# A change to a kernel

A Trainium2 kernel in raw Bass. Each change is traced through the code before it is run; then its result is given, and at the end why.

## The kernel

This version passes the check below. Parts that the changes do not touch are left out, as marked.

~~~python
from contextlib import ExitStack
import concourse.bass as bass
from concourse import mybir
F32 = mybir.dt.float32
BF16 = mybir.dt.bfloat16
ALU = mybir.AluOpType
ACT = mybir.ActivationFunctionType
AX = mybir.AxisListType
B = 16
T = 114
NP = 36
C = 256
KT = C // 128
PK = 768 // 128
GB = 4
G = B // GB
GT = GB * T
NH, HD = 16, 16
HQ = 4
NQ = NH // HQ
E = 8
# ... lines 22 to 30 left out
ROW = C + E
# ... lines 32 to 34 left out
RCOLS = RAT[-1]
def early_fusion(nc: bass.Bass, patches, h_base, tok_w, wkv, wq, bkv, bq, wproj, bproj, mask4, ident,
                 w1, b1, w2, b2, wr, br, route_consts, tssa_w, temp, head_of, head_to, out_w, out_b,
                 conv_col, conv_mask, conv_b, gamma, beta, lin_w, lin_b, ffn_w, ffn_bias, out):
    with ExitStack() as ctx:
        def sb(name, shape, dt=F32):
            return ctx.enter_context(nc.sbuf_tensor(name, shape, dt))
        def sem(name):
            return ctx.enter_context(nc.semaphore(name))
        bank = [ctx.enter_context(nc.psum_tensor(f"bank{i}", [128, 512], F32)) for i in range(8)]
        x_rows = nc.dram_tensor("x_rows", (B * T + 128, ROW), F32, kind="Internal").ap()
        h_rows = nc.dram_tensor("h_rows", (B * T + 128, C), F32, kind="Internal").ap()
        H = sb("h", [T, B, C])
        ID = sb("identity", [128, 128])
        EP = sb("eps", [128, 1])
        ONE = sb("ones_row", [1, 128])
        XN = sb("x_normed", [T, GB, C])
        XT = sb("x_normed_T", [128, KT, GT])
        ST = sb("ln_stats", [T, B, 6])
        MV = sb("ln_mean_var", [T, B, 2])
        SD = sb("ln_std", [T, B])
        RS = sb("ln_rstd", [T, B])
# ... lines 57 to 60 left out
        def finish_norm(stage):
            stats_made, std_made, aggregated = (sem(f"{stage}_{n}") for n in ("stats", "std", "aggr"))
            def on_vector(dve):
                for b in range(B):
                    ins = dve.bn_aggr(MV[:, b, :], ST[:, b, :])
# ... lines 66 to 80 left out
                def _(sp):
                    sp.dma_start(TW[:], tok_w).then_inc(tok_w_loaded, 16)
                    sp.dma_start(H[:], h_base).then_inc(h_loaded, 16)
                    sp.dma_start(ID[:], ident).then_inc(consts_loaded, 16)
                    sp.dma_start(PT[:], patches[0]).then_inc(patches_loaded, 16)
                    with sp.Fori(1, G) as g:
                        sp.wait_ge(tok_in_psum, g * 2)
                        sp.dma_start(PT[:], patches[bass.ds(g, 1)].rearrange("a p q k m -> (a p) q k m")).then_inc(patches_loaded, 16)
                @block.tensor
                def _(pe):
                    pe.wait_ge(tok_w_loaded, 16)
                    with pe.Fori(0, G) as g:
                        pe.wait_ge(patches_loaded, g * 16 + 16)
                        for q in range(2):
                            pe.wait_ge(tok_added, g * GB + 2 * q + 1)
                            for k in range(PK):
                                mm = pe.matmul(bank[q][:, 0:C], PT[:, q, k, :], TW[:, k, :], start=k == 0, stop=k == PK - 1)
                            mm.then_inc(tok_in_psum, 1)
# ... lines 99 to 116 left out
        def after(eng, signal, value):
            eng.wait_ge(signal, value)
            eng.sem_inc(waited, 1)
        def normalise(dve, g, xn_ready):
            for j in range(GB):
                b = g * GB + j
                dve.tensor_scalar(XN[:, j, :], H[:, bass.ds(b, 1), :].rearrange("p a c -> p (a c)"),
                                  MV[:, bass.ds(b, 1), 0], RS[:, bass.ds(b, 1)],
                                  ALU.subtract, ALU.mult).then_inc(xn_ready, 1)
        def row(t, b):
            return t[:, bass.ds(b, 1), :].rearrange("p a c -> p (a c)")
        with ExitStack() as p2:
            def psb(name, shape, dt=F32):
                return p2.enter_context(nc.sbuf_tensor(name, shape, dt))
# ... lines 131 to 146 left out
            xn_ready, xnT_in_psum, xnT_ready = sem("a_xn"), sem("a_xnT_psum"), sem("a_xnT")
            kv_in_psum, q_in_psum, kv_made, q_made = sem("kv_psum"), sem("q_psum"), sem("kv_made"), sem("q_made")
            bias_added = sem("bproj_added")
# ... lines 150 to 157 left out
                    def _(sp):
                        for dst, src in ((WKV, wkv), (WQ, wq), (BKV, bkv), (BQ, bq), (WP, wproj), (BP, bproj), (MF, mask4)):
                            sp.dma_start(dst[:], src).then_inc(attn_w_loaded, 16)
                    @block.gpsimd
                    def _(pool):
                        pool.memset(VS[:, :, :, HD:32], 0.0).then_inc(v_frame_set, 1)
                        pool.wait_ge(v_frame_set, 1)
                        pool.memset(VS[:, :, :, HD:HD + 1], 1.0).then_inc(v_frame_set, 1)
                        pool.wait_ge(attn_w_loaded, 16 * n_loads)
                        for g in range(G):
                            pool.wait_ge(xn_ready, g * GB + GB)
                            hs = H[:, g * GB:g * GB + GB, :]
                            pool.tensor_tensor(hs, hs, BP[:].rearrange("p (a c) -> p a c", a=1).to_broadcast([T, GB, C]), ALU.add).then_inc(bias_added, 1)
                        pool.wait_ge(bias_added, G)
                        pool.wait_ge(v_frame_set, 2)
                    @block.scalar
                    def _(act):
                        on_scalar(act)
                        for g in range(G):
                            for k in range(KT):
                                act.wait_ge(xnT_in_psum, g * KT + k + 1)
                                act.activation(XTA[:, k, :, g, :], bank[4 + 2 * (g % 2) + k][:, 0:GT].rearrange("p (b t) -> p b t", t=T), ACT.Copy).then_inc(xnT_ready, 1)
                        act.wait_ge(attn_w_loaded, 16 * n_loads)
                        for c in range(NH):
                            act.wait_ge(kv_in_psum, c + 1)
                            act.activation(KVA[:].rearrange("p g (t c) -> p g t c", c=NH)[:, :, :, c], bank[c % 2][:, 0:GT].rearrange("p (g t) -> p g t", t=T),
                                           ACT.Identity, bias=BKV[:, c:c + 1]).then_inc(kv_made, 1)
                        act.wait_ge(kv_made, NH)
                        act.activation(KV[:], KVA[:, 0, :], ACT.Copy).then_inc(kv_copied, 1)
                        act.wait_ge(kv_copied, 1)
# ... lines 188 to 240 left out
            y_in_psum, yT_ready, yrow_in_psum, y_normed, rd_made = (sem(n) for n in ("y_psum", "yT", "yrow_psum", "y_normed", "rd_made"))
            ynT_in_psum, ynT_ready, proj_in_psum, h_added, st_made = (sem(n) for n in ("ynT_psum", "ynT", "proj_psum", "h_added", "a_stats_made"))
# ... lines 243 to 246 left out
            with nc.Block() as block:
                @block.gpsimd
                def _(pool):
                    with pool.Fori(1, G) as g:
                        after(pool, s_in_psum, g * 16)
                        pool.tensor_copy(Q[:], QA[:, bass.ds(g, 1), :].rearrange("p a n -> p (a n)")).then_inc(q_copied, 1)
                        pool.tensor_copy(KV[:], KVA[:, bass.ds(g, 1), :].rearrange("p a n -> p (a n)")).then_inc(kv_copied, 1)
# ... lines 254 to 287 left out
                def _(dve):
# ... lines 289 to 308 left out
                    def add_to_h(g):
                        for j in range(GB):
# ... lines 311 to 314 left out
                            dve.bn_stats(row(ST, b), row(H, b)).then_inc(st_made, 1)
# ... lines 316 to 330 left out
                    dve.wait_ge(st_made, B)
                @block.tensor
                def _(pe):
# ... lines 334 to 366 left out
                    def apply_probs(g, q, late):
# ... lines 368 to 376 left out
                        mm.then_inc(y_in_psum, 1)
# ... lines 378 to 424 left out
        with ExitStack() as p3:
            def psb(name, shape, dt=F32):
                return p3.enter_context(nc.sbuf_tensor(name, shape, dt))
            XG = psb("moe_rows", [T, B, ROW])
            KEEPB = psb("kept_bf", [T, E, B], BF16)
            W1 = psb("w1", [128, 2, KT, HID])
            W2 = psb("w2", [128, 2, HT, C])
            B1 = psb("b1", [128, 2, HT])
            RC = psb("route_consts", [128, RCOLS])
# ... lines 434 to 566 stand in the diff
                TRI = psb("before", [T, T], BF16)
                ONES = psb("ones_bf", [T, 128], BF16)
                CN = psb("count", [T, E * B])
                INC = psb("count_incl", [T, E * B])
                P1 = psb("place", [T, E * B])
                GE = psb("place_ge", [T, E * B, NBLK + 1], BF16)
# ... lines 573 to 581 left out
                chain, count_in_psum, lane_made, list_in_psum = sem("list_chain"), sem("count_psum"), sem("lane_made"), sem("list_psum")
                with nc.Block() as block:
                    @block.tensor
                    def _(pe):
                        pe.wait_ge(chain, 2)
                        keep = KEEPB[:].rearrange("p e b -> p (e b)")
                        pe.matmul(bank[0][0:T, 0:E * B], TRI[:], keep, start=True, stop=True)
                        pe.matmul(bank[1][:, 0:E * B], ONES[:], keep, start=True, stop=True).then_inc(count_in_psum, 1)
                        for e in range(E):
                            pe.wait_ge(lane_made, e + 1)
                            for b in range(B):
                                mm = pe.matmul(bank[2][:, e * 3 * NBLK:(e + 1) * 3 * NBLK], OL[:, e % 2, b, :],
                                               OH[:, e * B + b].rearrange("p k j -> p (k j)"), start=b == 0, stop=b == B - 1)
                            mm.then_inc(list_in_psum, 1)
                    @block.vector
                    def _(dve):
                        n = [0]
                        def link(ins):
                            n[0] += 1
                            ins.then_inc(chain, 1)
                            dve.wait_ge(chain, n[0])
# ... lines 603 to 628 left out
                        link(dve.tensor_tensor_scan(upto, reset[0:1, 1:1 + E], ahead, 0.0, ALU.mult, ALU.add))
                        link(dve.tensor_tensor(ahead, upto, ahead, ALU.subtract))
                        link(dve.tensor_copy(TB[:], TF[:]))
                        dve.wait_ge(list_in_psum, E)
                        link(dve.tensor_copy(LS[:].rearrange("p e k j -> p (e k j)"), bank[2][:, 0:E * 3 * NBLK]))
                        link(dve.scalar_tensor_tensor(out=IDF[:], in0=LS[:, :, 2, :], scalar=float(T), in1=LS[:, :, 1, :], op0=ALU.mult, op1=ALU.add))
                        link(dve.tensor_scalar(PF[:], LS[:, :, 0, :], negpad, pad, ALU.mult, ALU.add))
                        link(dve.tensor_tensor(IDX[:], IDF[:], PF[:], ALU.add))
            with ExitStack() as p3c:
                def psb(name, shape, dt=F32):
                    return p3c.enter_context(nc.sbuf_tensor(name, shape, dt))
                IF = psb("token_by_block", [128, (E + 1) * NBLK + 1], I32)
                IG = psb("gather_tokens", [128, 1], I32)
                IS = psb("scatter_tokens", [128, 1], I32)
                GX = psb("gathered", [128, ROW])
                GXT = psb("gathered_T", [128, KT, 128])
# ... lines 645 to 653 stand in the diff
                        for s in range(2):
                            e = p * 2 + s
                            tokens = eng.value_load(TB[0:1, bass.ds(e, 1)], min_val=0, max_val=B * T)
                            ahead = eng.value_load(TB[0:1, bass.ds(e + E, 1)], min_val=0, max_val=E * NBLK)
                            with eng.Fori(0, NBLK // RUN) as r:
                                with eng.If(tokens > r * (RUN * 128)):
                                    with eng.Fori(0, RUN) as i:
                                        with eng.If(tokens > r * (RUN * 128) + i * 128):
                                            body(ahead + r * RUN + i, e, s, p)
                with nc.Block() as block:
                    @block.sync
                    def _(sp):
                        with sp.Fori(1, E // 2) as p:
# ... lines 667 to 673 stand in the diff
                        for g in range(G):
                            sp.dma_start(H[:, g * GB:g * GB + GB, :], h_rows[g * GT:g * GT + GT, :].rearrange("(b t) c -> t b c", t=T)).then_inc(h_back[g], 16)
                    @block.gpsimd
                    def _(pool):
                        def gather(made):
                            after(pool, idx_copied, made)
                            pool.indirect_dma_start(GX[:], None, x_rows, bass.IndirectOffsetOnAxis(ap=IG[:], axis=0)).then_inc(gathered, 16)
                        def add_rows(n, made):
                            after(pool, idx_copied, made)
# ... lines 683 to 688 stand in the diff
                        gather(2)
                        def body(u, e, s, p):
                            pool.wait_ge(gathered, u * 16 + 16)
                            pool.wait_ge(xT_in_psum, u + 1)
                            after(pool, weight_copied, u + 1)
                            pool.tensor_copy(IG[:], IF[:, bass.ds(u + 1, 1)]).then_inc(idx_copied, 1)
                            gather(u * 2 + 3)
                            after(pool, scattered, u * 16 + 16)
                            pool.tensor_copy(IS[:], IF[:, bass.ds(u, 1)]).then_inc(idx_copied, 1)
                            add_rows(u + 1, u * 2 + 4)
                        blocks(pool, body)
                    @block.scalar
                    def _(act):
                        act.sem_inc(hid_ready, GB)
                        def move_xT(n):
                            act.wait_ge(xT_in_psum, n + 1)
# ... lines 705 to 711 stand in the diff
                                act.activation(HB[:, i, :], bank[i % 4][:, at:at + 128], ACT.Gelu, bias=B1[:, s, i:i + 1]).then_inc(hid_ready, 1)
                            move_xT(u + 1)
                        blocks(act, body)
                    @block.vector
                    def _(dve):
                        dve.memset(YW[:], 0.0).then_inc(y_scaled, 1)
                        dve.tensor_scalar(IF[:], IDX[:, 0, 0:1].to_broadcast([128, (E + 1) * NBLK + 1]), 0.0, pad, ALU.mult, ALU.add).then_inc(table_made, 1)
                        for e in range(E):
                            ahead = dve.value_load(TB[0:1, E + e:E + e + 1], min_val=0, max_val=(E - 1) * NBLK)
                            dve.wait_ge(table_made, e + 1)
                            dve.tensor_copy(IF[:, bass.ds(ahead, NBLK)], IDX[:, e, :]).then_inc(table_made, 1)
                        def take_weights(n):
                            dve.wait_ge(gathered, n * 16 + 16)
                            dve.tensor_copy(GN[:], GX[:, C:C + E]).then_inc(weight_copied, 1)
                        take_weights(0)
                        dve.wait_ge(weight_copied, 1)
                        dve.tensor_copy(GC[:], GN[:]).then_inc(weight_moved, 1)
                        def body(u, e, s, p):
# ... lines 730 to 738 stand in the diff
                        blocks(dve, body)
                        for g in range(G):
                            dve.wait_ge(h_back[g], 16)
                            for b in range(g * GB, g * GB + GB):
                                dve.bn_stats(ST[:, b, :], H[:, b, :]).then_inc(st_made, 1)
                        dve.wait_ge(st_made, B)
                    @block.tensor
                    def _(pe):
                        pe.sem_inc(y_in_psum, 1)
                        def transpose_rows(n):
                            pe.wait_ge(gathered, n * 16 + 16)
                            for k in range(KT):
                                mm = pe.transpose(bank[4][:, k * 128:k * 128 + 128], GX[:, k * 128:k * 128 + 128], ID[:, :])
# ... lines 752 to 758 stand in the diff
                                at = 128 * (i // 4)
                                for k in range(KT):
                                    mm = pe.matmul(bank[i % 4][:, at:at + 128], W1[:, s, k, i * 128:i * 128 + 128], GXT[:, k, :], start=k == 0, stop=k == KT - 1)
                                mm.then_inc(hid_in_psum, 1)
                            pe.wait_ge(y_scaled, u + 1)
                            for i in range(HT):
                                if i == HT // 2:
                                    transpose_rows(u + 1)
                                pe.wait_ge(hid_ready, u * HT + i + 1 + GB)
                                mm = pe.matmul(bank[5][:, 0:C], HB[:, i, :], W2[:, s, i, :], start=i == 0, stop=i == HT - 1)
                            mm.then_inc(y_in_psum, 1)
                        blocks(pe, body)
        with ExitStack() as p4:
            def psb(name, shape, dt=F32):
                return p4.enter_context(nc.sbuf_tensor(name, shape, dt))
            HB_ = B // 2
# ... lines 775 to 778 left out
            HO = psb("head_of", [128, KT, NH])
# ... lines 780 to 782 left out
            WT = psb("w_T", [128, KT, B, T])
            WSQ = psb("w_sq_T", [128, KT, B, T])
            NS = psb("norm_sq", [128, KT, B])
            RI = psb("head_of_scaled", [128, KT, B, NH])
# ... lines 787 to 790 left out
            PIE = psb("pi_by_channel", [128, KT, B, T])
            PIW = psb("pi_w", [128, KT, B, T])
            PWW = psb("pi_w_sq", [128, 2, KT, GB, T])
            DOT = psb("dots", [128, KT, B])
            SPI = psb("pi_sum", [128, KT, B])
            OT = psb("tssa_out_T", [128, KT, B, T])
            ld = sem("tssa_loaded")
            xn_ready, xnT_in_psum, xnT_ready = sem("t_xn"), sem("t_xnT_psum"), sem("t_xnT")
            w_in_psum, w_ready, chain, norms_made = sem("w_psum"), sem("w_ready"), sem("tssa_chain"), sem("norms_made")
            s_in_psum, s_shifted, pi_exp, pi_made = sem("ts_psum"), sem("ts_shifted"), sem("pi_exp"), sem("pi_made")
            piT_in_psum, piT_ready, pie_in_psum, pie_ready, piw_made = sem("piT_psum"), sem("piT"), sem("pie_psum"), sem("pie"), sem("piw")
            oT_made, o_in_psum, h_added, bias_added, st_made = sem("oT"), sem("to_psum"), sem("t_h_added"), sem("t_bias"), sem("t_stats_made")
            on_vector, on_scalar = finish_norm("ln3")
            def four(t, g):
                return t[:, :, g * GB:g * GB + GB, :]
            with nc.Block() as block:
                @block.sync
                def _(sp):
                    for dst, src in ((AW, tssa_w), (OW, out_w), (OB, out_b), (TM, temp), (HO, head_of), (HTO, head_to)):
                        sp.dma_start(dst[:], src).then_inc(ld, 16)
                @block.gpsimd
                def _(pool):
                    pool.wait_ge(ld, 96)
                    for g in range(G):
                        pool.wait_ge(xn_ready, g * GB + GB)
                        hs = H[:, g * GB:g * GB + GB, :]
                        pool.tensor_tensor(hs, hs, OB[:].rearrange("p (a c) -> p a c", a=1).to_broadcast([T, GB, C]), ALU.add).then_inc(bias_added, 1)
                    for g in range(G):
                        pool.wait_ge(pie_ready, g + 1)
                        pool.tensor_tensor(four(PIW, g), four(PIE, g), four(WT, g), ALU.mult).then_inc(piw_made, 1)
                @block.scalar
                def _(act):
                    on_scalar(act)
                    def project(g):
                        for k in range(KT):
# ... lines 826 to 828 left out
                            ins = act.activation(four(WT, g)[:, k], w, ACT.Copy)
                        ins.then_inc(w_ready, 1)
                    def move_xT(g):
                        for k in range(KT):
                            act.wait_ge(xnT_in_psum, g * KT + k + 1)
                            act.activation(XT4[:, g % 2, k, :], bank[4 + k][:, 0:GT], ACT.Copy).then_inc(xnT_ready, 1)
                    def exp_half(h):
                        act.wait_ge(s_shifted, h + 1)
                        act.activation(PI[:, h * HB_:h * HB_ + HB_, :], SC[:, h * HB_:h * HB_ + HB_, :], ACT.Exp).then_inc(pi_exp, 1)
                    def move_piT(g):
                        act.wait_ge(piT_in_psum, g + 1)
                        act.activation(PIT[:, g * GB:g * GB + GB, :], bank[4 + g % 2][0:NH, 0:GT].rearrange("p (b t) -> p b t", t=T), ACT.Copy).then_inc(piT_ready, 1)
                    def spread(g):
                        act.wait_ge(pie_in_psum, g + 1)
                        for k in range(KT):
                            for j in range(GB):
                                b = g * GB + j
                                ins = act.activation(PIE[:, k, b, :], bank[2 * (g % 2) + k][:, j * T:j * T + T], ACT.Copy, accum_out=SPI[:, k, b:b + 1])
                        ins.then_inc(pie_ready, 1)
# ... lines 848 to 865 left out
                def _(dve):
                    on_vector(dve)
                    n = [0]
                    def link(ins):
                        n[0] += 1
                        ins.then_inc(chain, 1)
                        dve.wait_ge(chain, n[0])
                    def half(t, h):
                        return t[..., h * HB_:h * HB_ + HB_]
                    def norm_x(g):
                        if g >= 2:
                            dve.wait_ge(xnT_in_psum, (g - 1) * KT)
# ... lines 878 to 884 left out
                    def scale_heads(h):
# ... lines 886 to 888 left out
                        for k in range(KT):
                            ins = dve.tensor_tensor(RI[:, k, h * HB_:h * HB_ + HB_, :], HO[:, k:k + 1, :].to_broadcast([128, HB_, NH]),
# ... lines 891 to 911 left out
                    def attend(g):
# ... lines 913 to 919 left out
                        for k in range(KT):
                            ins = dve.scalar_tensor_tensor(out=OT[:, k, at, :], in0=PIW[:, k, at, :], scalar=-1.0,
# ... lines 922 to 1017 left out
        with ExitStack() as p5:
            def psb(name, shape, dt=F32):
                return p5.enter_context(nc.sbuf_tensor(name, shape, dt))
# ... lines 1021 to 1037 left out
            ld = sem("ffn_loaded")
            xn_ready, xnT_in_psum, xnT_ready = sem("f_xn"), sem("f_xnT_psum"), sem("f_xnT")
# ... lines 1040 to 1045 left out
                def _(sp):
                    for dst, src in ((CC, conv_col), (CM, conv_mask), (CB, conv_b), (GA, gamma), (BE, beta), (LW, lin_w), (LB, lin_b), (FW, ffn_w), (FB, ffn_bias)):
                        sp.dma_start(dst[:], src).then_inc(ld, 16)
                @block.gpsimd
                def _(pool):
                    pool.wait_ge(ld, 144)
                    for k in range(KT):
                        for br_ in range(2):
                            pool.tensor_scalar(CWT[:, k, 64 * br_:64 * br_ + 64], CM[:, k, :], CC[:, k, br_:br_ + 1], None, ALU.mult).then_inc(cw_made, 1)
                    with pool.Fori(0, G) as g:
                        after(pool, xn_ready, g * GB + GB)
                        pool.tensor_copy(X4[:, bass.ds(g * GB, GB), :], XN[:]).then_inc(x_kept, 1)
                        hs = H[:, bass.ds(g * GB, GB), :]
                        pool.tensor_tensor(hs, hs, FB[:].rearrange("p (a c) -> p a c", a=1).to_broadcast([T, GB, C]), ALU.add).then_inc(x_kept, 1)
                    pool.wait_ge(x_kept, 2 * G)
# ... lines 1061 to 1117 left out
            M8 = psb("top8", [T, 2, 2, 8])
            NM = psb("neg_max", [T, 2, 2])
            EE = psb("score_exp", [T, 2, 2, C])
            E8 = psb("top8_exp", [T, 2, 2, 8])
            REM = psb("score_rest", [T, 2, 2, C])
            TOP = psb("score_top", [T, 2, 2, C])
            SS = psb("score_sum", [T, 2, 2])
            RSS = psb("score_sum_recip", [T, 2, 2])
# ... lines 1126 to 1129 left out
            xab, l_in_psum, m8, ee, top, picked, scaled, xs_ready, os_ready, xsT_in_psum, xsT, in_psum, oo = (
# ... lines 1131 to 1151 left out
            with nc.Block() as block:
                @block.gpsimd
                def _(pool):
# ... lines 1155 to 1158 left out
                    def pick(b, s):
                        after(pool, top, b * NT + NT)
                        after(pool, os_ready, freed(b))
                        pool.tensor_tensor(TOP[:, s], EE[:, s], REM[:, s], ALU.subtract).then_inc(picked, 1)
                    def weigh(b, s):
                        after(pool, xsT_in_psum, freed(b))
                        after(pool, scaled, b + 1)
                        pool.tensor_tensor(XS[:, s, :], TOP[:, s, 1, :], row(X4, b), ALU.mult).then_inc(xs_ready, 1)
                        after(pool, in_psum, freed(b))
                        pool.tensor_tensor(OS[:, s, :], TOP[:, s, 0, :], row(FU, b), ALU.mult).then_inc(os_ready, 1)
                    pipeline(pool, ((2, copy_gate), (-1, pick), (-1, weigh)))
                @block.scalar
                def _(act):
                    def scale(b, s):
                        act.wait_ge(picked, b + 1)
                        for r in range(2):
                            ins = act.activation(TOP[:, s, r, :], TOP[:, s, r, :], ACT.Copy, scale=RSS[:, s, r:r + 1])
                        ins.then_inc(scaled, 1)
                    def exp_scores(b, s):
# ... lines 1178 to 1180 left out
                        for r in range(2):
                            act.activation(EE[:, s, r, :], bank[2 * s + r][0:T, 0:C], ACT.Exp, bias=NM[:, s, r:r + 1],
                                           accum_out=SS[:, s, r:r + 1])
                            ins = act.activation(E8[:, s, r, :], M8[:, s, r, :], ACT.Exp, bias=NM[:, s, r:r + 1])
                        ins.then_inc(ee, 1)
                    def move(b, s):
                        act.wait_ge(in_psum, freed(b))
                        act.wait_ge(xsT_in_psum, made(b))
                        act.activation(XST[:, s], bank[4 + s][:, 0:KT * T].rearrange("p (k t) -> p k t", k=KT), ACT.Copy).then_inc(xsT, 1)
                    def store(b, s):
                        act.wait_ge(stored[s], (b - s) * 8 + 16)
                        act.wait_ge(in_psum, made(b))
                        act.activation(OO[:, s, :], bank[6 + s][0:T, 0:C], ACT.Copy).then_inc(oo, 1)
                    pipeline(act, ((-1, scale), (1, exp_scores), (-2, store), (-1, move)))
                @block.vector
                def _(dve):
                    for two in (xsT_in_psum, xsT, in_psum, os_ready, oo):
                        dve.sem_inc(two, 2)
                    def row_max(b, s):
                        after(dve, l_in_psum, b + 1)
                        for r in range(2):
                            ins = dve.max(M8[:, s, r, :], bank[2 * s + r][0:T, 0:C])
                        ins.then_inc(m8, 1)
                        dve.wait_ge(m8, b * 2 + 1)
                        dve.tensor_scalar(NM[:, s, :], M8[:, s, :, 0], -1.0, None, ALU.mult).then_inc(m8, 1)
                    def search(b, s):
                        after(dve, ee, b + 1)
                        dve.reciprocal(RSS[:, s, :], SS[:, s, :]).then_inc(top, 1)
                        n = 1
                        for rnd in range(TOPK // 8):
# ... lines 1211 to 1215 left out
                            for r in range(2):
                                if rnd:
                                    after(dve, top, b * NT + n - 1)
                                src = EE if rnd == 0 else REM
                                dve.match_replace(REM[:, s, r, :], E8[:, s, r, :], src[:, s, r, :], 0.0).then_inc(top, 1)
# ... lines 1221 to 1224 left out
                def _(sp):
                    for s in range(2):
                        sp.sem_inc(stored[s], 16)
                    with sp.Fori(0, B // 2) as i:
                        for s in range(2):
                            sp.wait_ge(oo, made(i * 2 + s))
                            sp.dma_start(out[bass.ds(i * 2 + s, 1)].rearrange("b t c -> t (b c)"), OO[:, s, :]).then_inc(stored[s], 16)
                    for s in range(2):
                        sp.wait_ge(stored[s], 16 * (B // 2) + 16)
                @block.tensor
                def _(pe):
                    def logits(b, s):
# ... lines 1237 to 1243 left out
                        mm.then_inc(l_in_psum, 1)
# ... lines 1245 to 1259 left out
def _layout(i):
# ... lines 1261 to 1266 left out
    pt[:, :, :, 1:1 + NP] = p.reshape(768, B // 2, 2, NP)
    o["patches"] = pt.reshape(PK, 128, G, GB // 2, 128).transpose(2, 1, 3, 0, 4)
# ... lines 1269 to 1273 left out
    kt = lambda w: w.reshape(-1, 128, w.shape[-1]).transpose(1, 0, 2)
    o["tok_w"] = kt(a["L0_tok_W"])
    w = a["L0_attn_Wqkv"].reshape(C, 3, NH, HD)
    bb = a["L0_attn_bqkv"].reshape(3, NH, HD)
    z = np.zeros_like(w[:, 0])
    o["wkv"] = kt(np.concatenate([w[:, 1], w[:, 2]], -1).reshape(C, -1))
    o["wq"] = kt(np.concatenate([w[:, 0], z], -1).reshape(C, -1))
    o["bkv"] = np.tile(np.concatenate([bb[1], bb[2]], -1).T, (GB, 1))
# ... lines 1282 to 1287 stand in the diff
    o["ident"] = np.eye(128, dtype=f)
    o["w1"] = a["L0_ffn_W1"].reshape(E, KT, 128, HID).transpose(0, 2, 1, 3)
    o["b1"] = a["L0_ffn_b1"].reshape(E, HT, 128).transpose(0, 2, 1)
# ... lines 1291 to 1297 stand in the diff
             np.tile(np.arange(B) > 0, (128, E)), lane[:, None] < np.arange(T)]
    o["route_consts"] = np.concatenate([v.astype(f) for v in parts], 1)
    o["tssa_w"] = kt(a["L1_attn_qkv_w"].T)
    o["temp"] = rep(a["L1_attn_temp"])
    ho = np.repeat(np.eye(NH, dtype=f), HD, axis=0)
    o["head_of"] = kt(ho)
    o["head_to"] = ho.T.reshape(NH, KT, 128)
    o["out_w"] = kt(a["L1_attn_out_w"].T)
    o["out_b"] = rep(a["L1_attn_out_b"])
    cc = np.stack([a["L1_ffn_so_conv_w"].reshape(-1), a["L1_ffn_si_conv_w"].reshape(-1)], -1)
    o["conv_col"] = kt(cc)
    o["conv_mask"] = kt(np.repeat(np.eye(64, dtype=f), 4, axis=0))
    both = lambda n: np.concatenate([a[f"L1_ffn_so_{n}"], a[f"L1_ffn_si_{n}"]]).reshape(-1, 1)
# ... lines 1311 to 1327 left out
~~~

## The check

Each version is built for the chip and then run in the instruction-level simulator with its race detector on. The run must end, and the outputs must be finite and agree with the reference within bounds. A version can fail by a data race, a semaphore race, a deadlock, NaN or inf, wrong values, a read of memory that it has not written, or a refusal by the build. The simulator fills memory that was never written with NaN and refuses most reads of bytes that still belong to an earlier tile. The race detector takes semaphore waits and drains, with what follows from them, as order. Queue order serves between TensorE's matmuls and transposes, except in the row-tile case below; on another engine it does not order a compute instruction's write after an earlier compute instruction's read, whatever the distance. It also counts as data races, when nothing orders them, two engines on one PSUM bank and 32-partition quadrant, reads included; two matmuls from different row tiles of one tiling mode into one bank and quadrant; and two Pool instructions in which different Q7 cores both read or both write the same 16 partitions, the cores being counted from each operand's start partition. A wait on an engine's compute instruction covers its earlier compute instructions. Most reads of SBUF or PSUM bytes last written under another tensor's name are refused, padding included.

## Change 1, to the kernel above

~~~diff
--- before.py
+++ after.py
@@ -434,133 +434,112 @@
             IDX = psb("token_of_slot", [128, E, NBLK], I32)
             TB = psb("expert_counts", [1, 3 * E], I32)
             iota1, thr, pidx, pad, negpad, bidx, reset, tri = (RC[:, a:b] for a, b in zip(RAT[:-1], RAT[1:]))
+            B2 = psb("b2", [128, 2, C])
+            ZR = psb("zero_rows", [128, ROW])
             wld = [sem(f"experts_loaded{i}") for i in range(2)]
+            rows_stored = sem("rows_stored")
+            EXPERT_LOADED = 4 * 16
             def load_expert(sp, e, s):
                 for dst, src in ((W1[:, s], w1), (W2[:, s], w2), (B1[:, s], b1)):
-                    src = src[e] if isinstance(e, int) else src[bass.ds(e, 1)]
-                    if not isinstance(e, int):
-                        src = src.rearrange("a p k n -> (a p) k n") if len(src.shape) == 4 else src.rearrange("a p k -> (a p) k")
+                    src = src[bass.ds(e, 1)]
+                    src = src.rearrange("a p k n -> (a p) k n") if len(src.shape) == 4 else src.rearrange("a p k -> (a p) k")
                     sp.dma_start(dst, src).then_inc(wld[s], 16)
+                sp.dma_start(B2[:, s, :], b2[bass.ds(e, 1), :].to_broadcast([128, C])).then_inc(wld[s], 16)
             with ExitStack() as p3a:
                 def psb(name, shape, dt=F32):
                     return p3a.enter_context(nc.sbuf_tensor(name, shape, dt))
                 WR = psb("wr", [128, KT, E])
-                BR = psb("br", [E, 1])
-                B2 = psb("b2", [E, C])
-                LT = psb("logits_T", [E, GT])
-                LG = psb("logits", [T, GB, E])
-                M8 = psb("logits_sorted", [T, GB, E])
-                KEEP = psb("kept", [T, GB, E])
-                EX = psb("gate_exp", [T, GB, E])
-                SM = psb("gate_sum", [T, GB])
-                GT8 = psb("gates", [T, GB, E])
-                GTT = psb("gates_T", [E, GT])
-                ZR = psb("zero_rows", [128, ROW])
-                ld = sem("router_loaded")
+                BR = psb("br", [T, E])
+                XT3 = psb("moe_x_T", [128, 2, KT, GT])
+                LG = psb("logits", [T, B, E])
+                M8 = psb("logits_sorted", [T, B, E])
+                KEEP = psb("kept", [T, B, E])
+                EX = psb("gate_exp", [T, B, E])
+                SM = psb("gate_sum", [T, B])
+                ld, consts_in = sem("router_loaded"), sem("route_consts_loaded")
                 xn_ready, xnT_in_psum, xnT_ready = sem("m_xn"), sem("m_xnT_psum"), sem("m_xnT")
-                lT_in_psum, lT_ready, l_in_psum = sem("lT_psum"), sem("lT"), sem("l_psum")
-                gate, gate_exp, gT_in_psum, gT_ready = sem("gate"), sem("gate_exp_made"), sem("gT_psum"), sem("gT")
-                bias_in_psum, bias_added = sem("b2_psum"), sem("b2_added")
-                x_copied, zeros_set, rows_stored = sem("x_copied"), sem("zeros_set"), sem("rows_stored")
+                l_in_psum, chain, shifted, gate_exp, gates_made = sem("l_psum"), sem("gate_chain"), sem("logits_shifted"), sem("gate_exp_made"), sem("gates_made")
+                zeros_set = sem("zeros_set")
                 on_vector, on_scalar = finish_norm("ln2")
                 with nc.Block() as block:
                     @block.sync
                     def _(sp):
-                        for dst, src in ((WR, wr), (BR, br), (B2, b2), (RC, route_consts)):
+                        for dst, src in ((WR, wr), (BR, br)):
                             sp.dma_start(dst[:], src).then_inc(ld, 16)
-                        load_expert(sp, 0, 0)
-                        load_expert(sp, 1, 1)
+                        sp.dma_start(RC[:], route_consts).then_inc(consts_in, 16)
+                        sp.dma_start(h_rows[0:B * T, :].rearrange("(b t) c -> t b c", t=T), H[:]).then_inc(rows_stored, 16)
                         sp.wait_ge(zeros_set, 1)
                         sp.dma_start(x_rows[B * T:, :], ZR[:]).then_inc(rows_stored, 16)
                         sp.dma_start(h_rows[B * T:, :], ZR[:, 0:C]).then_inc(rows_stored, 16)
-                        with sp.Fori(0, G) as g:
-                            four = bass.ds(g * GB, GB)
-                            sp.wait_ge(x_copied, g + 1)
-                            sp.wait_ge(gate, g * 7 + 7)
-                            sp.dma_start(x_rows[0:B * T, :].rearrange("(b t) c -> t b c", t=T)[:, four, :], XG[:, four, :]).then_inc(rows_stored, 16)
-                            sp.wait_ge(bias_added, g * GB + 2 * GB)
-                            sp.dma_start(h_rows[0:B * T, :].rearrange("(b t) c -> t b c", t=T)[:, four, :], H[:, four, :]).then_inc(rows_stored, 16)
-                        sp.wait_ge(rows_stored, 16 * (2 + 2 * G))
+                        load_expert(sp, 0, 0)
+                        sp.wait_ge(gates_made, 1)
+                        sp.dma_start(x_rows[0:B * T, :].rearrange("(b t) c -> t b c", t=T), XG[:]).then_inc(rows_stored, 16)
+                        load_expert(sp, 1, 1)
+                        sp.wait_ge(consts_in, 16)
                     @block.gpsimd
                     def _(pool):
                         pool.memset(ZR[:], 0.0).then_inc(zeros_set, 1)
-                        with pool.Fori(0, G) as g:
-                            after(pool, xn_ready, g * GB + GB)
-                            pool.tensor_copy(XG[:, bass.ds(g * GB, GB), 0:C], XN[:]).then_inc(x_copied, 1)
                     @block.scalar
                     def _(act):
                         on_scalar(act)
-                        act.wait_ge(ld, 64)
-                        with act.Fori(0, G) as g:
+                        for g in range(G):
                             for k in range(KT):
                                 act.wait_ge(xnT_in_psum, g * KT + k + 1)
-                                act.activation(XT[:, k, :], bank[4 + k][:, 0:GT], ACT.Copy).then_inc(xnT_ready, 1)
-                            act.wait_ge(lT_in_psum, g + 1)
-                            act.activation(LT[:], bank[0][0:E, 0:GT], ACT.Identity, bias=BR[:]).then_inc(lT_ready, 1)
-                            act.wait_ge(gate, g * 7 + 3)
-                            act.activation(EX[:], EX[:], ACT.Exp).then_inc(gate_exp, 1)
-                            act.wait_ge(gT_in_psum, g + 1)
-                            act.activation(GTT[:], bank[2][0:E, 0:GT], ACT.Copy).then_inc(gT_ready, 1)
+                                act.activation(XT3[:, g % 2, k, :], bank[4 + 2 * (g % 2) + k][:, 0:GT], ACT.Copy).then_inc(xnT_ready, 1)
+                        act.wait_ge(shifted, 1)
+                        act.activation(EX[:], EX[:], ACT.Exp).then_inc(gate_exp, 1)
                     @block.vector
                     def _(dve):
+                        n = [0]
+                        def link(ins):
+                            n[0] += 1
+                            ins.then_inc(chain, 1)
+                            dve.wait_ge(chain, n[0])
+                        def over_experts(t):
+                            return t.rearrange("p (b a) -> p b a", a=1).to_broadcast([T, B, E])
                         on_vector(dve)
-                        dve.sem_inc(bias_added, GB)
-                        with dve.Fori(0, G) as g:
-                            four = bass.ds(g * GB, GB)
-                            normalise(dve, g, xn_ready)
-                            dve.wait_ge(l_in_psum, g + 1)
-                            dve.tensor_copy(LG[:], bank[1][0:T, 0:GB * E].rearrange("p (b e) -> p b e", e=E)).then_inc(gate, 1)
-                            after(dve, gate, g * 7 + 1)
-                            for b in range(GB):
-                                ins = dve.max(M8[:, b, :], LG[:, b, :])
-                            ins.then_inc(gate, 1)
-                            dve.wait_ge(gate, g * 7 + 2)
-                            second = M8[:, :, 1:2].to_broadcast([T, GB, E])
-                            dve.tensor_tensor(KEEPB[:, :, four].rearrange("p e b -> p b e"), LG[:], second, ALU.is_ge)
-                            dve.tensor_tensor(KEEP[:], LG[:], second, ALU.is_ge)
-                            dve.tensor_tensor(EX[:], LG[:], M8[:, :, 0:1].to_broadcast([T, GB, E]), ALU.subtract).then_inc(gate, 1)
-                            dve.wait_ge(gate_exp, g + 1)
-                            dve.tensor_tensor(EX[:], EX[:], KEEP[:], ALU.mult).then_inc(gate, 1)
-                            dve.wait_ge(gate, g * 7 + 4)
-                            dve.tensor_reduce(SM[:], EX[:], AX.X, ALU.add).then_inc(gate, 1)
-                            dve.wait_ge(gate, g * 7 + 5)
-                            dve.reciprocal(SM[:], SM[:]).then_inc(gate, 1)
-                            dve.wait_ge(gate, g * 7 + 6)
-                            inv = SM[:].rearrange("p (b a) -> p b a", a=1).to_broadcast([T, GB, E])
-                            dve.tensor_tensor(XG[:, four, C:C + E], EX[:], inv, ALU.mult)
-                            dve.tensor_tensor(GT8[:], EX[:], inv, ALU.mult).then_inc(gate, 1)
+                        for b in range(B):
+                            dve.tensor_scalar(XG[:, b, 0:C], H[:, b, :], MV[:, b, 0:1], RS[:, b:b + 1], ALU.subtract, ALU.mult).then_inc(xn_ready, 1)
+                        dve.wait_ge(l_in_psum, 1)
+                        link(dve.tensor_tensor(LG[:], bank[0][0:T, 0:B * E].rearrange("p (b e) -> p b e", e=E),
+                                               BR[:].rearrange("p (a e) -> p a e", a=1).to_broadcast([T, B, E]), ALU.add))
+                        for b in range(B):
+                            ins = dve.max(M8[:, b, :], LG[:, b, :])
+                        link(ins)
+                        second = M8[:, :, 1:2].to_broadcast([T, B, E])
+                        dve.tensor_tensor(EX[:], LG[:], M8[:, :, 0:1].to_broadcast([T, B, E]), ALU.subtract).then_inc(shifted, 1)
+                        dve.tensor_tensor(KEEPB[:].rearrange("p e b -> p b e"), LG[:], second, ALU.is_ge)
+                        link(dve.tensor_tensor(KEEP[:], LG[:], second, ALU.is_ge))
+                        dve.wait_ge(gate_exp, 1)
+                        link(dve.tensor_tensor(EX[:], EX[:], KEEP[:], ALU.mult))
+                        link(dve.tensor_reduce(SM[:], EX[:], AX.X, ALU.add))
+                        link(dve.reciprocal(SM[:], SM[:]))
+                        dve.tensor_tensor(XG[:, :, C:C + E], EX[:], over_experts(SM[:]), ALU.mult).then_inc(gates_made, 1)
+                        dve.wait_ge(gates_made, 1)
+                    @block.tensor
+                    def _(pe):
+                        def transpose_x(g):
+                            pe.wait_ge(xn_ready, g * GB + GB)
+                            if g >= 2:
+                                pe.wait_ge(xnT_ready, (g - 1) * KT)
+                            for k in range(KT):
+                                for j in range(GB):
+                                    mm = pe.transpose(bank[4 + 2 * (g % 2) + k][:, j * T:j * T + T], XG[:, g * GB + j, k * 128:k * 128 + 128], ID[0:T, 0:T])
+                                mm.then_inc(xnT_in_psum, 1)
+                        def route(g):
+                            pe.wait_ge(xnT_ready, g * KT + KT)
                             for j in range(GB):
                                 b = g * GB + j
-                                dve.wait_ge(bias_in_psum, g * GB + j + 1)
-                                dve.tensor_tensor(row(H, b), bank[3 + 4 * (j % 2)][0:T, 0:C], row(H, b), ALU.add).then_inc(bias_added, 1)
-                            dve.wait_ge(x_copied, g + 1)
-                        dve.wait_ge(gate, 7 * G)
-                        dve.wait_ge(bias_added, B + GB)
-                    @block.tensor
-                    def _(pe):
-                        pe.wait_ge(ld, 64)
-                        with pe.Fori(0, G) as g:
-                            pe.wait_ge(xn_ready, g * GB + GB)
-                            for k in range(KT):
-                                for b in range(GB):
-                                    mm = pe.transpose(bank[4 + k][:, b * T:b * T + T], XN[:, b, k * 128:k * 128 + 128], ID[0:T, 0:T])
-                                mm.then_inc(xnT_in_psum, 1)
-                            pe.wait_ge(xnT_ready, g * KT + KT)
-                            for k in range(KT):
-                                mm = pe.matmul(bank[0][0:E, 0:GT], WR[:, k, :], XT[:, k, :], start=k == 0, stop=k == KT - 1)
-                            mm.then_inc(lT_in_psum, 1)
-                            after(pe, lT_ready, g + 1)
-                            for b in range(GB):
-                                mm = pe.transpose(bank[1][0:T, b * E:b * E + E], LT[:, b * T:b * T + T], ID[0:E, 0:E])
-                            mm.then_inc(l_in_psum, 1)
-                            pe.wait_ge(gate, g * 7 + 7)
-                            for b in range(GB):
-                                mm = pe.transpose(bank[2][0:E, b * T:b * T + T], GT8[:, b, :], ID[0:T, 0:T])
-                            mm.then_inc(gT_in_psum, 1)
-                            pe.wait_ge(gT_ready, g + 1)
-                            for b in range(GB):
-                                pe.wait_ge(bias_added, g * GB + b + GB - 1)
-                                pe.matmul(bank[3 + 4 * (b % 2)][0:T, 0:C], GTT[:, b * T:b * T + T], B2[:, :], start=True, stop=True).then_inc(bias_in_psum, 1)
+                                for k in range(KT):
+                                    mm = pe.matmul(bank[0][0:T, b * E:b * E + E], XT3[:, g % 2, k, j * T:j * T + T], WR[:, k, :], start=k == 0, stop=k == KT - 1)
+                            if g == G - 1:
+                                mm.then_inc(l_in_psum, 1)
+                        pe.wait_ge(ld, 32)
+                        transpose_x(0)
+                        for g in range(G):
+                            if g + 1 < G:
+                                transpose_x(g + 1)
+                            route(g)
             with ExitStack() as p3b:
                 def psb(name, shape, dt=F32):
                     return p3b.enter_context(nc.sbuf_tensor(name, shape, dt))
@@ -645,9 +624,10 @@
                 GN = psb("weights_next", [128, E])
                 GC = psb("weights_now", [128, E])
                 HB = psb("hidden", [128, HT, 128])
+                YB = psb("expert_out", [128, C])
                 YW = psb("weighted", [128, C])
-                (table_made, idx_copied, gathered, weight_copied, weight_moved, xT_in_psum, xT_ready, hid_in_psum, hid_ready, y_in_psum, y_scaled, scattered, st_made) = (
-                    sem(f"moe_{n}") for n in ("table_made", "idx_copied", "gathered", "weight_copied", "weight_moved", "xT_psum", "xT", "hid_psum", "hid", "y_psum", "y_scaled", "scattered", "stats_made"))
+                (table_made, idx_copied, gathered, weight_copied, weight_moved, xT_in_psum, xT_ready, hid_in_psum, hid_ready, y_in_psum, y_moved, y_scaled, scattered, st_made) = (
+                    sem(f"moe_{n}") for n in ("table_made", "idx_copied", "gathered", "weight_copied", "weight_moved", "xT_psum", "xT", "hid_psum", "hid", "y_psum", "y_moved", "y_scaled", "scattered", "stats_made"))
                 h_back = [sem(f"h_back{g}") for g in range(G)]
                 def blocks(eng, body):
                     with eng.Fori(0, E // 2) as p:
@@ -667,7 +647,7 @@
                             for s in range(2):
                                 done = sp.value_load(TB[0:1, bass.ds(p * 2 + s + 2 * E - 2, 1)], min_val=0, max_val=E * NBLK)
                                 after(sp, y_in_psum, done + 1)
-                                sp.wait_ge(wld[s], p * 48)
+                                sp.wait_ge(wld[s], p * EXPERT_LOADED)
                                 load_expert(sp, p * 2 + s, s)
                         total = sp.value_load(TB[0:1, 3 * E - 1:3 * E], min_val=1, max_val=E * NBLK)
                         sp.wait_ge(scattered, total * 16 + 16)
@@ -683,6 +663,7 @@
                             after(pool, y_scaled, n + 1)
                             pool.indirect_dma_start(h_rows, bass.IndirectOffsetOnAxis(ap=IS[:], axis=0), YW[:], None, compute_op=ALU.add).then_inc(scattered, 16)
                         pool.wait_ge(table_made, 1 + E)
+                        pool.wait_ge(rows_stored, 4 * 16)
                         pool.tensor_copy(IS[:], RC[:, RAT[3]:RAT[3] + 1]).then_inc(idx_copied, 1)
                         add_rows(0, 1)
                         pool.tensor_copy(IG[:], IF[:, 0:1]).then_inc(idx_copied, 1)
@@ -705,7 +686,7 @@
                             act.activation(GXT[:].rearrange("p k t -> p (k t)"), bank[4][:, 0:KT * 128], ACT.Copy).then_inc(xT_ready, 1)
                         move_xT(0)
                         def body(u, e, s, p):
-                            act.wait_ge(wld[s], p * 48 + 48)
+                            act.wait_ge(wld[s], (p + 1) * EXPERT_LOADED)
                             for i in range(HT):
                                 act.wait_ge(hid_in_psum, u * HT + i + 1)
                                 at = 128 * (i // 4)
@@ -730,9 +711,12 @@
                             dve.wait_ge(weight_moved, u + 1)
                             take_weights(u + 1)
                             dve.wait_ge(scattered, u * 16 + 16)
+                            dve.wait_ge(wld[s], (p + 1) * EXPERT_LOADED)
                             dve.wait_ge(y_in_psum, u + 2)
                             wge = GC[:, bass.ds(e, 1)]
-                            dve.tensor_scalar(YW[:], bank[5][:, 0:C], wge, None, ALU.mult).then_inc(y_scaled, 1)
+                            dve.tensor_tensor(YB[:], bank[5][:, 0:C], B2[:, s, :], ALU.add).then_inc(y_moved, 1)
+                            dve.wait_ge(y_moved, u + 1)
+                            dve.tensor_scalar(YW[:], YB[:], wge, None, ALU.mult).then_inc(y_scaled, 1)
                             dve.wait_ge(weight_copied, u + 2)
                             dve.wait_ge(y_scaled, u + 2)
                             dve.tensor_copy(GC[:], GN[:]).then_inc(weight_moved, 1)
@@ -752,7 +736,7 @@
                             mm.then_inc(xT_in_psum, 1)
                         transpose_rows(0)
                         def body(u, e, s, p):
-                            pe.wait_ge(wld[s], p * 48 + 48)
+                            pe.wait_ge(wld[s], (p + 1) * EXPERT_LOADED)
                             pe.wait_ge(xT_ready, u + 1)
                             for i in range(HT):
                                 pe.wait_ge(hid_ready, u * HT + i + 1)
@@ -1282,6 +1266,7 @@
     o["bq"] = np.tile(np.concatenate([bb[0], np.zeros_like(bb[0])], -1).T, (GB, 1))
     o["wproj"] = kt(a["L0_attn_Wproj"])
     rep = lambda v: np.tile(v.reshape(1, -1), (T, 1))
+    o["br"] = rep(a["L0_ffn_br"])
     o["bproj"] = rep(a["L0_attn_bproj"])
     m = np.where(np.arange(T)[None, :] <= np.arange(T)[:, None], 0.0, NEG)
     o["mask4"] = np.tile(m, (1, HQ)).astype(f)
@@ -1291,7 +1276,6 @@
     o["w2"] = a["L0_ffn_W2"].reshape(E, HT, 128, C).transpose(0, 2, 1, 3)
     o["b2"] = a["L0_ffn_b2"]
     o["wr"] = kt(a["L0_ffn_Wr"])
-    o["br"] = a["L0_ffn_br"].reshape(E, 1)
     lane = np.arange(128.0)
     parts = [np.tile(lane + 1, (128, 1)), np.tile(128.0 * np.arange(NBLK + 1) + 1, (128, 1)), lane[:, None],
              B * T + lane[:, None], -B * T - lane[:, None], np.tile(np.arange(float(B)), (128, E)),
~~~

### Trace

**Step 1. The hunks, in order.**
- Scope p3: `B2` becomes `[128, 2, C]` and `ZR` moves up from p3a. `rows_stored` moves up too, and `EXPERT_LOADED = 64` is new. `load_expert` gains a fourth DMA, into `B2[:, s, :]`, on `wld[s]`.
- Router block p3a: `XT3` has two slots, and `BR`, `LG`, `M8`, `KEEP`, `EX`, `SM` cover all of B. `LT`, `GTT` and `GT8` go. Banks are 0 and 4 to 7. The bias matmuls into H go, and the final wait on `rows_stored` leaves the block.
- p3c: adds `YB`, `y_moved`, a Pool wait for `rows_stored` at 64, and waits on `wld[s]` in units of 64. The vector body adds `B2[:, s, :]` before scaling.
- Host layout: `br` is repeated over T rows and `b2` stays `[E, C]`.

**Step 2. Row stores.** Four DMAs increment `rows_stored`: H to `h_rows`, two from ZR, and XG to `x_rows`. Their total is 64. Could a gather or scatter start before they land? `pool.wait_ge(rows_stored, 4 * 16)` stands before `add_rows(0, 1)` and `gather(2)`, and 64 needs all four. XG, ZR and H outlive p3a, so the later block cannot reuse their bytes. H is next written by the `h_back` loads. Those follow SP's wait for `scattered` at `total * 16 + 16`, and every scatter follows the Pool wait. ZR is stored only after `sp.wait_ge(zeros_set, 1)`. This closes.

**Step 3. Constants and router loads.** `pe.wait_ge(ld, 32)` takes both WR and BR. The vector engine reads BR after `l_in_psum`, which PE raises after that wait. RC has its own semaphore, waited for at the end of SP's program. Neither count can be met by a partial set.

**Step 4. Transposes and XT3.** PE order is t0, t1, r0, t2, r1, t3, r2, r3.
- g=0 uses banks 4 and 5, g=1 uses 6 and 7, and g=2 uses 4 and 5 again. Before t2, `pe.wait_ge(xnT_ready, 2)` means ScalarE has finished both reads of g=0. Before t3 the value is 4, which covers g=1.
- Does ScalarE overwrite `XT3[:, 0]` at g=2 while r0 reads it? It waits for `xnT_in_psum` at 5, raised by t2. t2 comes after r0 on PE, and TensorE matmuls complete in program order. At g=3 the wait for 7 covers r1.
- Each bank receives 4*114 = 456 fp32 columns on 128 partitions, all written before the copy.

**Step 5. Logits in bank 0.** Each (b) group writes 8 columns, with k=0 start and k=1 stop back to back. By the Trainium skill's account of PSUM, a starting matmul clears the written-bits of the whole bank but not the data. No other group is open between k=0 and k=1, so each sum is right. 16*8 = 128 columns fit. VectorE reads only after the last matmul raises `l_in_psum`.

**Step 6. Gate chain.** LG, then M8, each go through `link`. EX is shifted and `shifted` rises. ScalarE exponentiates in place, and VectorE waits for `gate_exp` before the product. KEEPB's write precedes the linked KEEP write, so that wait covers it. The SM steps are linked. XG's gate columns end in `gates_made`, and SP waits for it before storing XG. PE's earlier reads touch columns 0:C only. XG's first C columns are H minus mean times rstd, as before. Nothing is open here.

**Step 7. Arithmetic of the moved bias.** Formerly H gained the sum of gate times b2. Now each scattered row is `(y + B2[:, s, :]) * wge`, and the accumulated sum is the same. Padding rows carry zero weights from ZR, so they add zero. The values agree if B2 holds the right expert.

**Step 8. Vector operands and YB.** `bank[5]` in PSUM plus B2 in SBUF is one PSUM input, which VectorE allows. YB is read after `dve.wait_ge(y_moved, u + 1)`: block 0 waits for 1 and raises 1. YB's next write follows `dve.wait_ge(y_scaled, u + 2)`, which covers its read. PE's next use of bank 5 waits for `y_scaled`, later than the new PSUM read. YW's write follows the wait for `scattered` at `u*16+16`.

**Step 9. Load counts.** First loads bring each `wld[s]` to 64. Readers at p=0 wait for 64, at p=1 for 128, and at p=3 for 256. SP reloads at p after waiting for p*64, so a later load's increments cannot stand in for an earlier one's. The vector wait may run beside the next load's increments, but 64 was already complete before those were issued. No semaphore value is ambiguous.

**Step 10. Reuse of B2's slot.** SP's release for the reload is:

`after(sp, y_in_psum, done + 1)`, then `sp.wait_ge(wld[s], p * EXPERT_LOADED)`, then `load_expert(sp, p * 2 + s, s)`.

`y_in_psum` starts at 1 from `pe.sem_inc(y_in_psum, 1)`, and block u's last matmul takes it to u+2. `done` is read at entry `p*2 + s + 2E - 2`, the blocks counted up to and including expert e-2.

Take p=1, s=0 and suppose expert 0 has n blocks. `done` is n and SP waits for n+1. Block u = n-1 raises exactly n+1, so SP is released when expert 0's last W2 matmul ends.

Is that after every reader of slot 0? W1 and W2 are read by PE, which is covered. B1 is read by ScalarE before `hid_ready`, which PE awaits before that matmul, so it is covered. B2 is read by VectorE in:

`dve.wait_ge(y_in_psum, u + 2)` then `dve.tensor_tensor(YB[:], bank[5][:, 0:C], B2[:, s, :], ALU.add)`.

For u = n-1 that wait is also for n+1. The same increment frees both VectorE's read of `B2[:, 0, :]` and SP's DMA into it.

**Step 11. Does anything else order them?** SP's remaining wait, on `wld[0]` at 64, concerns loads only. `y_moved` and `y_scaled` would show that the read is done, but SP waits for neither in the loop. The three DMAs issued ahead of the B2 one give no order against a VectorE read. `scattered` is awaited by SP only after the loop. For s=1 and for p=2 and 3 the value again names the last matmul of expert e-2. Only a later block's matmul, which PE holds behind `y_scaled`, would imply the read, and SP does not ask for it.

**Step 12. Remaining places.** The broadcast load fills all 128 partitions of each B2 slot, and VectorE waits for 64 before the first read. HID is not printed, so no space total can be formed. The visible growth is a few KiB per partition.

**Step 13. Weighing.** The router rewrite and the row stores close. The B2 reload has no order against VectorE's read in the last block of expert e-2, and no schedule supplies one. Timing may keep the values right, since W1 and W2 are issued first, but a detector that judges by order should report DRAM-to-SBUF DMA write against VectorE read on B2. The forecast is a data race.

Verdict before the run: it fails with a data race (chance of passing: 5 in 100).

### Result

The version failed with a data race.

~~~text
RaceCondition: Single-core race (core 0)
WRITE(b2) without proper synchronization with prior op READ(b2) which is DVE instruction #392, but this WRITE is only synchronized with DVE instructions through #389. The current op is SDMA packets on HWDGE queue of SP (qSPDynamicHW) engines 0,1,2,3,4,5,6,7,8,9,10,11,12,13,14,15 (#32 on engine 0).
Prior Instruction I-3234 : DVE TensorTensor wait:S[moe_y_psum]>=R[DVE_tmp_3231] out=[dt.float32@expert_out_set:[[256, 128], [1, 256]]] in=[dt.float32@bank5_set:[[512, 128], [1, 256]], dt.float32@b2_set:[[512, 128], [1, 256]]] op=AluOpType.add  update:S[moe_y_moved]++1
Current Instruction I-2501 :  SP DMACopy out=[dt.float32@b2_set:[[512, 128], [1, 256]], R64[SP_bcreg0_lo:SP_bcreg0_hi]] in=[dt.float32@in_b2_set:R[SP_tmp_2499][[0, 128], [1, 256]], R64[SP_bcreg0_lo:SP_bcreg0_hi]] queue=qSPDynamicHW mode=Copy oob_is_err=True cce_op=AluOpType.bypass single_packet=False ant_dge_precooked=True  update:S[experts_loaded0]+=16
~~~

## Trying a fix

Step 10 found this fault. The READ(b2), DVE #392, is the add that raises `moe_y_moved`; the WRITE is the fourth DMA of `load_expert`, synchronized only through DVE #389. The release must follow that add, so SP should wait for `y_moved` at `done` instead.

~~~diff
--- before.py
+++ after.py
@@ -647,5 +647,5 @@
                             for s in range(2):
                                 done = sp.value_load(TB[0:1, bass.ds(p * 2 + s + 2 * E - 2, 1)], min_val=0, max_val=E * NBLK)
-                                after(sp, y_in_psum, done + 1)
+                                after(sp, y_moved, done)
                                 sp.wait_ge(wld[s], p * EXPERT_LOADED)
                                 load_expert(sp, p * 2 + s, s)
~~~

Block u raises `y_moved` to u + 1 after its B2 read, so `done` names the last block of expert e-2. VectorE waited for `y_in_psum` at u + 2 before that add, so the PE and ScalarE reads stay covered. An empty prefix gives a wait for 0. That last add needs only earlier loads and scatters, so no cycle appears. The remaining risk is a fault that this race hid, in the later blocks; it looks small. Chance of passing: 90 in 100.

The patched version passed the check.

The patched version passed, so the simulator no longer finds the reload unordered against the add; it was not run on a chip. The patch cures the fault and keeps the moved bias. It gives up the overlap of the reload with that last add and its waits. The forecast's "needs only earlier loads and scatters" is false: the add also waits for `gathered` and `y_in_psum`.

## Why change 1 failed

The increment that frees a slot must follow its last reader, a rule that the code and the message bear out. Before the change the slots held W1, W2 and B1. Their reads are all done when an expert's last matmul completes, so `y_in_psum` was a sound release. `B2` was loaded once and read in the router block.

A chip is exposed too. The Trainium skill's architecture overview calls unsynchronised access to the same memory a real hazard between independent engines. The failing version was not run on a chip, and the three DMAs issued first may hide the corruption there.

The trace in hindsight. The forecast of a data race was right. Steps 10 and 11 decided it, and both hold: the first found the shared release, the second that SP's other waits give no order. The run of the patched version confirms that `y_moved`, which step 11 named as showing that the read is done, is enough.

Step 1 is wrong about one buffer: `BR` becomes `[T, E]`, repeated over the T rows and broadcast over B when it is read, so it does not itself cover B. The forecast did not rest on this. The pass bears out the closures in steps 2 to 9 as far as the simulator goes. Step 12 could form no space total because `HID` is left out, and the build accepted the kernel. Step 13's "Timing may keep the values right" was not tested.

To carry over. When a buffer is added to a group of slots reloaded on one release signal, list the readers of the new buffer and check that the awaited increment comes after each of them, not merely at the event that lets the reader start.
